# A change to a kernel

A Trainium2 kernel in raw Bass. Each change is traced through the code before it is run; then its result is given, and at the end why.

## The inputs

From the reference program:

~~~python
kernel_name = 'mk_vit_tower_cls_d2_tok_img256_r4_6039fd'
~~~

The reference program's inputs, by name, type and shape:

~~~text
x: float32 [32, 3, 128, 128]
cls_tok: float32 [1, 1, 64]
L0_tok_Wp: float32 [768, 64]
L0_tok_bp: float32 [64]
L0_tok_W1: float32 [2, 64]
L0_tok_b1: float32 [64]
L0_tok_W2: float32 [64, 64]
L0_tok_b2: float32 [64]
L0_attn_Wq: float32 [64, 512]
L0_attn_bq: float32 [512]
L0_attn_Wk: float32 [64, 512]
L0_attn_bk: float32 [512]
L0_attn_Wv: float32 [64, 512]
L0_attn_bv: float32 [512]
L0_attn_Wu: float32 [512, 64]
L0_attn_bu: float32 [64]
L0_ffn_Wr: float32 [64, 8]
L0_ffn_br: float32 [8]
L0_ffn_W1: float32 [8, 64, 64]
L0_ffn_b1: float32 [8, 64]
L0_ffn_g1: float32 [8, 64]
L0_ffn_be1: float32 [8, 64]
L0_ffn_m1: float32 [8, 64]
L0_ffn_v1: float32 [8, 64]
L0_ffn_W2: float32 [8, 64, 64]
L0_ffn_b2: float32 [8, 64]
L0_ffn_g2: float32 [8, 64]
L0_ffn_be2: float32 [8, 64]
L0_ffn_m2: float32 [8, 64]
L0_ffn_v2: float32 [8, 64]
L0_ffn_Wo: float32 [8, 64, 64]
L0_ffn_bo: float32 [8, 64]
L1_attn_p_ri: float32 [64, 2]
L1_attn_q_ri: float32 [64, 2]
L1_attn_lambda_ri: float32 [64, 2]
L1_attn_B_ri: float32 [64, 64, 2]
L1_attn_Ct_ri: float32 [64, 64, 2]
L1_attn_D: float32 [1, 1, 64]
L1_attn_log_step: float32 [64]
L1_ffn_gate_w: float32 [64, 8]
L1_ffn_gate_b: float32 [8]
L1_ffn_w1: float32 [8, 64, 256]
L1_ffn_b1: float32 [8, 256]
L1_ffn_w2: float32 [8, 256, 64]
L1_ffn_b2: float32 [8, 64]
~~~

## The kernel

This version passes the check below. Parts that the changes do not touch are left out, as marked.

~~~python
from contextlib import ExitStack
import numpy as np
import concourse.bass as bass
from concourse import mybir
B, CH, IMG, P = 32, 3, 128, 16
D = 64
NG = IMG // P
NPOS = NG * NG
L = NPOS + 1
KT = CH * P * P // 128
NH = 8
G = 4
GB = B // G
PAIRS = B // 2
NE = 8
# ... lines 16 to 23 stand in the diff
KW = D + L + 1
BCH = [(0, 7), (7, 7), (14, 6), (20, 6), (26, 6)]
F32 = mybir.dt.float32
BF16 = mybir.dt.bfloat16
U32 = mybir.dt.uint32
ALU = mybir.AluOpType
ACT = mybir.ActivationFunctionType
X = mybir.AxisListType.X
def shape_constants():
# ... lines 33 to 37 left out
    i, j = np.arange(128)[:, None] % 64, np.arange(64)[None]
    c128[:, 128 + L:192 + L] = np.where(j <= i, 0.0, -1.0e30)
    c128[:, 192 + L:] = i == j
    k = np.concatenate([np.full(D, -1), np.arange(L), [0]])
    ang = 2 * np.pi * ((l[:, None] * np.maximum(k, 0)[None]) % L) / L
# ... lines 43 to 53 stand in the diff
    for e in range(NE):
        sel[e, e // 2, 64 * (e % 2):64 * (e % 2) + 64] = 1.0
    return {"c128": c128, "cl": cl.astype(np.float32), "cr": cr.astype(np.float32), "cxy": xy.astype(np.float32),
            "csel": sel.reshape(NE, EP * 128).astype(np.float32)}
def build(nc, t, out):
    kd = nc.dram_tensor("kernel_windows", (L, D, L), F32, kind="Internal").ap()
    slots = nc.dram_tensor("expert_slots", (NE * SL, D), F32, kind="Internal").ap()
    yslots = nc.dram_tensor("expert_out", (NE * SL, D), F32, kind="Internal").ap()
    ctx = ExitStack()
    with ctx:
        def sb(name, shape, dt=F32):
            return ctx.enter_context(nc.sbuf_tensor(name, shape, dt))
        def sem(name):
            return ctx.enter_context(nc.semaphore(name))
        ps = ctx.enter_context(nc.psum_tensor("ps", [128, 8, 512], F32))
        rx = sb("rx", [128, NX * 2048])
        rxt = sb("rxt", [128, KT * 1024])
        rz = sb("rz", [128, 8192])
        rv = sb("rv", [128, 8192])
# ... lines 73 to 79 stand in the diff
        xr = [rv[:, 4096 + 2048 * i:6144 + 2048 * i].rearrange("p (k g n) -> p k g n", k=2, g=NG) for i in range(2)]
        g_w = rs[:, 0:32 * L].rearrange("p (h l) -> p h l", h=32)
        g_inv = rs[:, 32 * L:64 * L].rearrange("p (h l) -> p h l", h=32)
        g_winv = rs[:, 64 * L:96 * L].rearrange("p (h l) -> p h l", h=32)
# ... lines 84 to 91 left out
        xb = rv[:, 5120:5120 + NE * SC * D].rearrange("p (c d) -> p c d", d=D)
        yb = rv[:, 0:NE * SC * D].rearrange("p (c d) -> p c d", d=D)
        xe = rz[:, 0:NE * SL].rearrange("p (e s) -> p e s", e=NE)
        hm = [rz[:, 4096 + 768 * i:4864 + 768 * i].rearrange("p (f s) -> p f s", f=2) for i in range(2)]
        up = rx[:, 0:PAIRS * D].rearrange("p (c d) -> p c d", d=D)
# ... lines 97 to 104 stand in the diff
        c128 = sb("c128_sb", [128, 128 + L + 128])
# ... lines 106 to 115 stand in the diff
        ones = sb("ones", [1, 64])
        expo = sb("expo", [128, 2 * GB])
        hh = sb("hh", [L, B, D])
        uu = sb("uu", [L, B, D])
        bst = sb("bst", [L, 4 * G, GB, 6])
        ut = sb("ut", [128, B, L])
        lsum, ldif, lsqd, lmean, lvs, lrs = (sb(n, [L, 4 * B, k]) for n, k in (
            ("lsum", 2), ("ldif", 1), ("lsqd", 1), ("lmean", 1), ("lvs", 1), ("lrs", 1)))
        wp = sb("wp", [128, KT, D])
        w1t, w2t, bpt = sb("w1t", [3, D]), sb("w2t", [L, D]), sb("bpt", [1, D])
        rr, posb = sb("rr", [L, NPOS]), sb("posb", [NPOS, D])
# ... lines 127 to 135 left out
        bc = sb("bc", [128, 4, 32])
# ... lines 137 to 141 left out
        zeros = sb("zeros", [128, 256])
# ... lines 143 to 161 left out
        gwa = sb("gwa", [L, NE])
        ra = rs[0:L, 0:1536].rearrange("p (a n) -> p a n", a=6)
        ohb = sb("ohb", [L, 256], BF16)
        rb = rs[0:L, 1536:1536 + 12 * B].rearrange("p (a b) -> p a b", a=12)
        ixs, ixg = sb("ixs", [128, PAIRS], U32), sb("ixg", [128, PAIRS], U32)
        crow = sb("crow", [L, 2, B], U32)
        ics, icg, cc = sb("ics", [B, 1], U32), sb("icg", [B, 1], U32), sb("cc", [B, 1])
        cp_ = sb("cp_", [128, PAIRS])
        cl_in, ft_part = sem("cl_in"), sem("ft_part")
        cst_in, tok_in, qkv_in, s4_in, cls_in = (sem(n) for n in ("cst_in", "tok_in", "qkv_in", "s4_in", "cls_in"))
        bn_in, ffn_in, moe_in = sem("bn_in"), sem("ffn_in"), sem("moe_in")
        x_in = [sem(f"x_in{i}") for i in range(2 * CH)]
        wp_in = sem("wp_in")
        w2_zero = sem("w2_zero")
        set_v, set_p = sem("set_v"), sem("set_p")
        wt_done, wt_cp, mn_done, mn_cp = sem("wt_done"), sem("wt_cp"), sem("mn_done"), sem("mn_cp")
        r_done, r_cp, pos_done, pos_cp = sem("r_done"), sem("r_cp"), sem("pos_done"), sem("pos_cp")
        bt_done, bt_cp = sem("bt_done"), sem("bt_cp")
        bn_done, bn_cp, bn_pow, bn_ok = sem("bn_done"), sem("bn_cp"), sem("bn_pow"), sem("bn_ok")
        vstep = sem("vstep")
        g_exp, g_outer, g_shift, g_sq, g_recip, g_prod = (sem(n) for n in (
            "g_exp", "g_outer", "g_shift", "g_sq", "g_recip", "g_prod"))
        g_den, vab_ok, kk_done, kk_cp, at_ok, kx_done, kx_ok = (sem(n) for n in (
# ... lines 185 to 191 stand in the diff
        s_done, msk_ok, mx_ok, sub_ok, exp_ok, sum_ok, rc_ok, p_ok = (sem(n) for n in (
            "s_done", "msk_ok", "mx_ok", "sub_ok", "exp_ok", "sum_ok", "rc_ok", "p_ok"))
        pt_done, pt_cp, pv_done, bu_add, o_add = (sem(n) for n in ("pt_done", "pt_cp", "pv_done", "bu_add", "o_add"))
        ft_ok, lg_done, rt_exp, w_ok, wtt_done, wtt_cp, wb_done, wb_cp, bow_add = (sem(n) for n in (
            "ft_ok", "lg_done", "rt_exp", "w_ok", "wtt_done", "wtt_cp", "wb_done", "wb_cp", "bow_add"))
        l1_done, r1_ok, l2_done, r2_ok, wm_ok, l3_step, y3_cp, yt_done, y_add = (sem(n) for n in (
            "l1_done", "r1_ok", "l2_done", "r2_ok", "wm_ok", "l3_step", "y3_cp", "yt_done", "y_add"))
# ... lines 199 to 212 stand in the diff
            return x[:, GB * g:GB * g + GB]
        def pairs_of(x, a, g=0, n=B):
            return x[:, GB * g + a:GB * g + n:2]
# ... lines 216 to 228 left out
        def _(sp):
            sp.dma_start(c128[:, :], t["c128"]).then_inc(cst_in, 16)
            for c in range(2 * CH):
# ... lines 232 to 235 left out
                sp.dma_start(rx[:, q:q + 2048], src).then_inc(x_in[c], 16)
            sp.dma_start(cl[:, :], t["cl"]).then_inc(cl_in, 16)
            for j, name in enumerate(("v1", "g1", "b1", "m1", "be1", "v2", "g2", "b2", "m2", "be2")):
                sp.dma_start(bnr[EP * j:EP * j + EP, :],
# ... lines 240 to 247 stand in the diff
            sp.wait_ge(kk_done, 1)
# ... lines 249 to 262 left out
            sp.wait_ge(pv_done, PAIRS)
            sp.dma_start(cr, t["cr"]).then_inc(moe_in, 16)
            sp.dma_start(gwa[0:D, :], t["L1_ffn_gate_w"]).then_inc(moe_in, 16)
            sp.dma_start(gwa[D:L, :], t["L1_ffn_gate_b"].unsqueeze(0)).then_inc(moe_in, 16)
            sp.wait_ge(w1_zero, 1)
            sp.dma_start(w1e[0:D, :, :], t["L1_ffn_w1"].rearrange("e d f -> d e f")).then_inc(moe_in, 16)
            sp.dma_start(w1e[D:L, :, :], t["L1_ffn_b1"].unsqueeze(0)).then_inc(moe_in, 16)
            sp.dma_start(w2e[:, :, :, :], t["L1_ffn_w2"].rearrange("e (f p) d -> p e f d", p=128)).then_inc(moe_in, 16)
            sp.dma_start(b2e[:, :, :], t["L1_ffn_b2"].partition_broadcast(128)).then_inc(moe_in, 16)
# ... lines 272 to 299 stand in the diff
            po.dma_start(cxy[:, :], t["cxy"]).then_inc(tok_in, 16)
            po.dma_start(w1t[0:2, :], t["L0_tok_W1"]).then_inc(tok_in, 16)
            po.dma_start(w1t[2:3, :], t["L0_tok_b1"].unsqueeze(0)).then_inc(tok_in, 16)
            po.dma_start(w2t[0:D, :], t["L0_tok_W2"]).then_inc(tok_in, 16)
            po.dma_start(w2t[D:L, :], t["L0_tok_b2"].unsqueeze(0)).then_inc(tok_in, 16)
            po.dma_start(bpt[:, :], t["L0_tok_bp"].unsqueeze(0)).then_inc(tok_in, 16)
# ... lines 306 to 384 left out
            po.memset(xe[D:128, :, :], 0.0).then_inc(xe_one, 1)
            po.wait_ge(xe_one, 1)
            po.memset(xe[D:L, :, :], 1.0).then_inc(xe_one, 1)
            po.wait_ge(xe_one, 2)
            po.memset(w1e[D:128, :, :], 0.0).then_inc(w1_zero, 1)
            po.wait_ge(w1_zero, 1)
            for i, n in ((2 * G, 2), (2 * G + 2, 1), (2 * G + 3, 1), (3 * G, 2), (3 * G + 2, 2)):
                centre(i)
# ... lines 393 to 402 stand in the diff
            po.wait_ge(uc_in, 16)
            po.wait_ge(ic_in, 32)
            po.indirect_dma_start(out=slots, out_offset=bass.IndirectOffsetOnAxis(ap=ics[:, :], axis=0),
                                  in_=uc, in_offset=None, bounds_check=NE * SL - 1,
                                  oob_is_err=False).then_inc(sc_out, 16)
            po.wait_ge(y_out, 16 * NE)
            po.indirect_dma_start(out=yc, out_offset=None, in_=yslots,
                                  in_offset=bass.IndirectOffsetOnAxis(ap=icg[:, :], axis=0),
                                  bounds_check=NE * SL - 1, oob_is_err=False).then_inc(yc_in, 16)
# ... lines 412 to 418 stand in the diff
            for w, n in zip(wqkv, "qkv"):
                sc.dma_start(w[0:D, :], t[f"L0_attn_W{n}"]).then_inc(qkv_in, 16)
                sc.dma_start(w[D:L, :], t[f"L0_attn_b{n}"].unsqueeze(0)).then_inc(qkv_in, 16)
            sc.dma_start(wu[:, :, :], t["L0_attn_Wu"].rearrange("(h e) d -> e h d", h=NH)).then_inc(qkv_in, 16)
            def patches(c):
# ... lines 424 to 432 stand in the diff
                    if i == 0 and q == 0:
                        sc.wait_ge(set_p, N_SET_P)
                    b0 = GB * (i % G) + 4 * q
                    src = bank(turn_bank(i, q), 4 * L, D).rearrange("p (b l) -> p b l", b=4)
                    if attention:
                        sc.copy(ut[0:D, b0:b0 + 4, 1:L], src[:, :, 0:D])
                        sc.copy(ut[0:D, b0:b0 + 4, 0:1], src[:, :, D:L]).then_inc(ut_cp, 1)
                    else:
                        sc.copy(ut[0:D, b0:b0 + 4, :], src).then_inc(ut_cp, 1)
            def keys(g, h):
                sc.wait_ge(z_done, NH * g + h + 1)
                sc.copy(zz[g][:, :, h, :], bank(h % 2).rearrange("p (b j) -> p b j", b=GB)).then_inc(z_cp, 1)
            def values(g, q):
                sc.wait_ge(v_done, 4 * g + q + 1)
                b0 = GB * g + 2 * q
                sc.copy(vv[:, b0:b0 + 2].rearrange("p b h d -> p (b h d)"), bank(2)).then_inc(v_cp, 1)
            def expo_(p):
                sc.wait_ge(sub_ok, p + 1)
                sc.activation(sx[p % 3], sx[p % 3], ACT.Exp, scale=float(D) ** -0.5).then_inc(exp_ok, 1)
            def ptcopy(p):
# ... lines 453 to 455 left out
                sc.copy(pt[p % 2], bank(5)).then_inc(pt_cp, 1)
            patches(0)
            patches(1)
# ... lines 459 to 470 stand in the diff
            for q in range(4):
# ... lines 472 to 507 left out
            def mixed(c):
# ... lines 509 to 512 left out
                sc.copy(y3[c % 2][:, 0:n], bank(4 + c % 2, n)).then_inc(y3_cp, 1)
            steps = EP * len(BCH)
            for k in range(STEP3[-1] + 1):
# ... lines 516 to 521 left out
                if k == 5:
                    sc.wait_ge(rt_exp, 1)
                    sc.activation(rt[:, 8:16], bank(6, NE, L), ACT.Exp, bias=rt[:, 0:1],
# ... lines 525 to 552 stand in the diff
            def chain(ins):
                ins.then_inc(vstep, 1)
                steps[0] += 1
                ve.wait_ge(vstep, steps[0])
# ... lines 557 to 571 left out
            def scale(i):
                ve.wait_ge(ln_pow, variances(i))
                ve.wait_ge(ln_cen, i + 1)
                ve.tensor_tensor(grp(uu, i % G), grp(uu, i % G),
                                 lrs[:, GB * i:GB * i + GB, :].broadcast_to([L, GB, D]), ALU.mult).then_inc(ln_u, 1)
# ... lines 577 to 584 left out
            def patches(c):
                for r in (4 * c, 4 * c + 2):
# ... lines 587 to 599 stand in the diff
                patches(c)
            ve.wait_ge(pos_done, 1)
            ve.tensor_copy(posb[:, :], bank(7, D, NPOS)).then_inc(pos_cp, 1)
# ... lines 603 to 614 left out
            for i in range(6):
                ve.wait_ge(wt_done, i + 1)
# ... lines 617 to 623 stand in the diff
            x_re, x_im = bc[:, 2, :], bc[:, 3, :]
# ... lines 625 to 671 left out
            for g in range(2, 4):
                mean(g)
# ... lines 674 to 684 stand in the diff
            def rowmax(p):
# ... lines 686 to 688 left out
                ve.tensor_tensor(by_head(sx[p % 3]), by_head(bank(3 + p % 2)),
                                 cmask.unsqueeze(1).broadcast_to([128, NH, 64]), ALU.add).then_inc(msk_ok, 1)
                ve.wait_ge(msk_ok, p + 1)
                ve.tensor_reduce(mx[:, p % 3], by_head(sx[p % 3]), X, ALU.max).then_inc(mx_ok, 1)
                ve.wait_ge(mx_ok, p + 1)
                ve.tensor_tensor(by_head(sx[p % 3]), by_head(sx[p % 3]),
                                 mx[:, p % 3].unsqueeze(2).broadcast_to([128, NH, 64]), ALU.subtract).then_inc(sub_ok, 1)
# ... lines 696 to 837 left out
            mean(3 * G - 1)
# ... lines 839 to 847 stand in the diff
                                 bank(q, 512, L).rearrange("p (h b) -> p b h", h=16), ALU.add).then_inc(cv_add, 1)
# ... lines 849 to 853 left out
            mean(3 * G + 3)
# ... lines 855 to 919 stand in the diff
                chain(ve.tensor_scalar(r1, y, 0.0, 1.0e4, ALU.is_gt, ALU.mult))
                chain(ve.tensor_scalar(r2, y, 0.0, -1.0e4, ALU.is_lt, ALU.mult))
                chain(ve.tensor_tensor(r1, r1, r2, ALU.add))
                chain(ve.copy_predicated(r1, ok, y))
                ve.tensor_tensor(h, h, r1, ALU.add).then_inc(fin_ok, 1)
            ve.wait_ge(yc_in, 16)
            ve.wait_ge(icc_in, 16)
# ... lines 927 to 938 stand in the diff
                for k in range(2):
                    pe.wait_ge(xr_ok, 2 * c + k + 1)
                    for g in range(2):
                        r = 4 * c + 2 * k + g
                        if r >= 4:
                            pe.wait_ge(xt_ca if g else xt_cv, (r - 4) // 2 + 1)
# ... lines 945 to 970 stand in the diff
                    for j in range(4):
                        m = pe.transpose(bank(turn_bank(i, q), L, D, L * j), uu[:, GB * (i % G) + 4 * q + j, :],
                                         ident[0:L, 0:L])
                    m.then_inc(ut_done, 1)
            def keys(g, h):
                if h >= 2:
                    pe.wait_ge(z_cp, NH * g + h - 1)
                else:
                    pe.wait_ge(ut_cp, 2 * g + 2)
# ... lines 980 to 995 left out
            pe.matmul(bank(6, NPOS, D), w1t[:, :], cxy[:, :], start=True, stop=True).then_inc(r_done, 1)
            turn_patches(2)
            pe.wait_ge(r_cp, 1)
            pe.matmul(bank(7, D, NPOS), rr[:, :], w2t[:, :], start=True, stop=False)
# ... lines 1000 to 1007 stand in the diff
            pe.wait_ge(pos_cp, 1)
            pe.wait_ge(xt_cv, 12)
            pe.wait_ge(xt_ca, 12)
            for i in range(6):
                for j in range(4):
                    h = 4 * (i % 2) + j
# ... lines 1014 to 1025 stand in the diff
                if h % 4 == 3:
                    m.then_inc(mn_done, 1)
            for h in range(NH):
# ... lines 1029 to 1037 stand in the diff
                keys(0, 2 * q + 1)
# ... lines 1039 to 1045 stand in the diff
                for a in range(2):
                    b = 2 * p + a
                    m = pe.matmul(ps[D * a:D * a + D, 3 + p % 2, :], ut[:, b, 1:L],
                                  zz[b // GB][:, b % GB].rearrange("p h j -> p (h j)"), start=True, stop=True)
# ... lines 1050 to 1176 left out
            pe.wait_ge(ln_u, 3 * G)
# ... lines 1178 to 1180 left out
            for h in range(D):
                m = pe.matmul(bank(h // 16, B, L, B * (h % 16)), toep[:, h, :], uu[:, :, h], start=True, stop=True)
                if h % 16 == 15:
                    m.then_inc(cv_done, 1)
# ... lines 1185 to 1226 stand in the diff
                pe.wait_ge(f1_cv, e + 1)
                if e >= 2:
# ... lines 1229 to 1235 stand in the diff
                if e < NE:
# ... lines 1237 to 1239 left out
                if e >= 2:
# ... lines 1241 to 1246 stand in the diff
_INS = ["x", "cls_tok", "L0_tok_Wp", "L0_tok_bp", "L0_tok_W1", "L0_tok_b1", "L0_tok_W2", "L0_tok_b2",
# ... lines 1248 to 1268 left out
~~~

## The check

Each version is built for the chip and then run in the instruction-level simulator with its race detector on. The run must end, and the outputs must be finite and agree with the reference within bounds. A version can fail by a data race, a semaphore race, a deadlock, NaN or inf, wrong values, a read of memory that it has not written, or a refusal by the build. The simulator fills memory that was never written with NaN and refuses most reads of bytes that still belong to an earlier tile.

## Change 1, to the kernel above

~~~diff
--- before.py
+++ after.py
@@ -16,8 +16,9 @@
 EP = NE // 2
 F = 256
 CAP = -(-5 * B * L // (4 * NE))
-SL = 384
-SC = SL // 128
+SC = -(-CAP // 128)
+SP = -(-CAP // SC)
+SL = SC * SP
 DROP = 1.0e6
 LN_EPS, BN_EPS = 1e-5, 1e-3
 RSC = 2.0 ** -24
@@ -43,11 +44,10 @@
     used = (k >= 0)[None] / L
     pos = np.concatenate([np.arange(1, L), [0]])
     tri = (pos[:, None] <= pos[None]).astype(np.float64)
-    base = np.repeat(np.arange(NE) * SL, B)
-    chained = np.tile((np.arange(B) > 0) * 1.0, NE)
-    first = np.tile(NE - np.arange(NE), B)
+    chained = np.tile((np.arange(B // 2) > 0) * 1.0, NE)
+    first = np.tile(NE - np.arange(NE), B // 2)
     cl = np.concatenate([np.cos(ang) * used, np.sin(ang) * used, tau[:, None], tri], axis=1)
-    cr = np.tile(np.concatenate([base, chained, first]), (L, 1))
+    cr = np.tile(np.concatenate([chained, first]), (L, 1))
     n = np.arange(NPOS)
     xy = np.stack([n // NG / (NG - 1), n % NG / (NG - 1), np.ones(NPOS)])
     sel = np.zeros((NE, EP, 128))
@@ -73,7 +73,6 @@
         rs = sb("rs", [128, 3 * 32 * L])
         ximg = rx[:, :].rearrange("p (c y x) -> p c y x", c=NX, y=P)
         xt = rxt[:, :].rearrange("p (k b y x) -> p k b y x", k=KT, y=NG, x=NG)
-        et = rx[:, 2048:3072].rearrange("p (a n) -> p a n", a=2)
         zz = [r.rearrange("p (b h j) -> p b h j", b=GB, h=NH) for r in
               (rz[:, 0:4096], rz[:, 4096:8192], rx[:, 0:4096], rx[:, 4096:8192])]
         vv = rv[:, :].rearrange("p (b h d) -> p b h d", b=B, h=NH // 2)
@@ -97,8 +96,8 @@
         yg = rx[:, 1024:1024 + PAIRS * D].rearrange("p (c d) -> p c d", d=D)
         hp = rx[:, 2048:2048 + PAIRS * D].rearrange("p (c d) -> p c d", d=D)
         uc, yc, hc = (rx[0:B, 3072 + D * i:3072 + D * i + D] for i in range(3))
-        r1_, r2_ = (rx[:, 3328 + 256 * i:3584 + 256 * i] for i in range(2))
-        fin = rx[:, 3840:4096].bitcast(U32)
+        fin_, r1_, r2_ = (rx[:, 3328 + 384 * i:3712 + 384 * i] for i in range(3))
+        fin = fin_.bitcast(U32)
         w1e = rx[:, 8192:8192 + NE * F].rearrange("p (e f) -> p e f", e=NE)
         w2e = rxt[:, 4160:4160 + NE * 2 * D].rearrange("p (e f d) -> p e f d", e=NE, f=2)
         b2e = rxt[:, 5184:5184 + NE * D].rearrange("p (e d) -> p e d", e=NE)
@@ -106,10 +105,10 @@
         ident, ttab, cmask = c128[:, 0:128], c128[:, 128:128 + L], c128[:, 128 + L:192 + L]
         ident2 = c128[:, 192 + L:]
         cl = sb("cl_sb", [L, 2 * KW + 1 + L])
-        cr = rs[0:L, 2048:2048 + 3 * NE * B]
+        cr = rs[0:L, 2048:2048 + NE * B]
         o = 2 * KW + 1
         cosx, sinx, tau, tri = cl[:, 0:KW], cl[:, KW:2 * KW], cl[:, o - 1:o], cl[:, o:o + L]
-        ebase, chained, first = (cr[:, NE * B * i:NE * B * (i + 1)] for i in range(3))
+        chained, first = cr[:, 0:NE * B // 2], cr[:, NE * B // 2:]
         cxy = sb("cxy_sb", [3, NPOS])
         tribf = sb("tribf", [L, L], BF16)
         onebf = sb("onebf", [L, L], BF16)
@@ -185,7 +184,7 @@
             "g_den", "vab_ok", "kk_done", "kk_cp", "at_ok", "kx_done", "kx_ok"))
         kd_out, t_in, t_zero = sem("kd_out"), sem("t_in"), sem("t_zero")
         xr_ok, xt_done, xt_cv, xt_ca = sem("xr_ok"), sem("xt_done"), sem("xt_cv"), sem("xt_ca")
-        emb_done, et_cp, lt_done, h0_ok = sem("emb_done"), sem("et_cp"), sem("lt_done"), sem("h0_ok")
+        emb_done, h0_ok = sem("emb_done"), sem("h0_ok")
         ln_mean, ln_vs, ln_cen, ln_pow, ln_u = (sem(n) for n in ("ln_mean", "ln_vs", "ln_cen", "ln_pow", "ln_u"))
         ut_done, ut_cp = sem("ut_done"), sem("ut_cp")
         z_done, z_cp, v_done, v_cp = sem("z_done"), sem("z_cp"), sem("v_done"), sem("v_cp")
@@ -199,14 +198,14 @@
         cv_done, cv_add = sem("cv_done"), sem("cv_add")
         gt_done, gt_sub, gt_exp, oh_ok, pre_done, idx_ok, co_ok = (sem(n) for n in (
             "gt_done", "gt_sub", "gt_exp", "oh_ok", "pre_done", "idx_ok", "co_ok"))
+        ixg_ok = sem("ixg_ok")
         z_out, sc_out, xe_one, w1_zero = sem("z_out"), sem("sc_out"), sem("xe_one"), sem("w1_zero")
-        xb_in = [sem(f"xb_in{i}") for i in range(2)]
+        xb_in = [sem(f"xb_in{i}") for i in range(4)]
         xe_done, xe_cp, f1_done, f1_ca, f1_cv, f2_done, yb_ok, y_out = (sem(n) for n in (
             "xe_done", "xe_cp", "f1_done", "f1_ca", "f1_cv", "f2_done", "yb_ok", "y_out"))
         yg_in = [sem(f"yg_in{g}") for g in range(G)]
         yc_in, uc_in, hc_in, ic_in, icc_in = sem("yc_in"), sem("uc_in"), sem("hc_in"), sem("ic_in"), sem("icc_in")
         up_ok, hp_ok, fin_ok, o_out = sem("up_ok"), sem("hp_ok"), sem("fin_ok"), sem("o_out")
-        hm_zero, g_stat, gat_cp = sem("hm_zero"), sem("g_stat"), sem("gat_cp")
         def bank(i, n=512, rows=128, at=0):
             return ps[0:rows, i, at:at + n]
         def grp(x, g):
@@ -240,8 +239,7 @@
                              t["L0_ffn_" + name].rearrange("(p e) h -> p (e h)", e=2)).then_inc(bn_in, 16)
             sp.wait_ge(set_p, N_SET_P)
             for q in range(NE * SC // 4):
-                sp.dma_start(slots[512 * q:512 * q + 512, :].rearrange("(p c) d -> p (c d)", p=128),
-                             zeros[:, :]).then_inc(z_out, 16)
+                sp.dma_start(slots.rearrange("(p q c) d -> q p (c d)", p=SP, c=4)[q], zeros[0:SP, :]).then_inc(z_out, 16)
             sp.dma_start(wra[0:D, :], t["L0_ffn_Wr"]).then_inc(ffn_in, 16)
             sp.dma_start(wra[D:L, :], t["L0_ffn_br"].unsqueeze(0)).then_inc(ffn_in, 16)
             sp.dma_start(bof[:, :], t["L0_ffn_bo"]).then_inc(ffn_in, 16)
@@ -272,28 +270,29 @@
             sp.wait_ge(ln_u, 4 * G)
             sp.dma_start(uc, uu[D:L, :, :]).then_inc(uc_in, 16)
             sp.dma_start(hc, hh[D:L, :, :]).then_inc(hc_in, 16)
-            sp.wait_ge(idx_ok, 6)
+            sp.wait_ge(idx_ok, 5)
             sp.dma_start(ics[:, :], crow[D:L, 0, :]).then_inc(ic_in, 16)
+            sp.wait_ge(ixg_ok, 3)
             sp.dma_start(icg[:, :], crow[D:L, 1, :]).then_inc(ic_in, 16)
             sp.wait_ge(co_ok, 1)
-            sp.dma_start(cc[:, :], rb[D:L, 11, :]).then_inc(icc_in, 16)
+            sp.dma_start(cc[:, :], rb[D:L, 10, :]).then_inc(icc_in, 16)
             sp.wait_ge(sc_out, 16 * (PAIRS + 1))
-            for q in range(2):
-                n = NE * SC // 2
-                sp.dma_start(xb[:, n * q:n * q + n, :],
-                             slots[128 * n * q:128 * n * (q + 1), :].rearrange("(c p) d -> p c d", p=128)
+            for q in range(4):
+                n = NE // 4
+                sp.dma_start(xb[0:SP, SC * n * q:SC * n * (q + 1), :].rearrange("p (e c) d -> p e (c d)", e=n),
+                             slots[SL * n * q:SL * n * (q + 1), :].rearrange("(e p c) d -> p e (c d)", e=n, c=SC)[0:SP]
                              ).then_inc(xb_in[q], 16)
             for e in range(NE):
                 sp.wait_ge(yb_ok, e + 1)
-                sp.dma_start(yslots[SL * e:SL * e + SL, :].rearrange("(c p) d -> p c d", p=128),
-                             yb[:, SC * e:SC * e + SC, :]).then_inc(y_out, 16)
+                sp.dma_start(yslots[SL * e:SL * e + SL, :].rearrange("(p c) d -> p (c d)", c=SC)[0:SP],
+                             yb[0:SP, SC * e:SC * e + SC, :].rearrange("p c d -> p (c d)")).then_inc(y_out, 16)
             sp.wait_ge(fin_ok, 1)
             sp.dma_start(out[:, 0, :], hc).then_inc(o_out, 16)
-            for c in range(4):
+            for c, (p0, n) in enumerate(OCH):
                 sp.wait_ge(fin_ok, c + 2)
                 for a in range(2):
-                    sp.dma_start(out[GB * c + a:GB * c + GB:2, 1:L, :].rearrange("b l d -> l b d"),
-                                 hp[D * a:D * a + D, 4 * c:4 * c + 4, :]).then_inc(o_out, 16)
+                    sp.dma_start(out[2 * p0 + a:2 * (p0 + n):2, 1:L, :].rearrange("b l d -> l b d"),
+                                 hp[D * a:D * a + D, p0:p0 + n, :]).then_inc(o_out, 16)
             sp.wait_ge(o_out, 16 * 9)
         @block.gpsimd
         def _(po):
@@ -393,10 +392,11 @@
                 if n == 2:
                     centre(i + 1)
                 root(i, n)
-            po.wait_ge(idx_ok, 6)
             po.wait_ge(z_out, 16 * NE * SC // 4)
             po.wait_ge(up_ok, 2 * G)
             for c in range(PAIRS):
+                if c % (PAIRS // 2) == 0:
+                    po.wait_ge(idx_ok, 4 * c // PAIRS + 2)
                 po.indirect_dma_start(out=slots, out_offset=bass.IndirectOffsetOnAxis(ap=ixs[:, c:c + 1], axis=0),
                                       in_=up[:, c, :], in_offset=None, bounds_check=NE * SL - 1,
                                       oob_is_err=False).then_inc(sc_out, 16)
@@ -412,7 +412,7 @@
             for c in range(PAIRS):
                 po.indirect_dma_start(out=yg[:, c, :], out_offset=None, in_=yslots,
                                       in_offset=bass.IndirectOffsetOnAxis(ap=ixg[:, c:c + 1], axis=0),
-                                      bounds_check=NE * SL - 1, oob_is_err=False).then_inc(yg_in[c // 4], 16)
+                                      bounds_check=NE * SL - 1, oob_is_err=False).then_inc(yg_in[max(i for i in range(4) if OCH[i][0] <= c)], 16)
         @block.scalar
         def _(sc):
             sc.dma_start(wp[:, :, :], t["L0_tok_Wp"].rearrange("(k p) d -> p k d", p=128)).then_inc(wp_in, 16)
@@ -424,9 +424,6 @@
                 for r in (4 * c + 1, 4 * c + 3):
                     sc.wait_ge(xt_done, r + 1)
                     move_patches(sc, r).then_inc(xt_ca, 1)
-            def embedded(a):
-                sc.wait_ge(emb_done, a + 1)
-                sc.copy(et[:, a, :], bank(4)).then_inc(et_cp, 1)
             def turned(i, attention):
                 for q in range(2):
                     sc.wait_ge(ut_done, 2 * i + q + 1)
@@ -459,12 +456,10 @@
             sc.wait_ge(r_done, 1)
             sc.activation(rr[0:D, :], bank(6, NPOS, D), ACT.Relu).then_inc(r_cp, 1)
             patches(2)
-            embedded(0)
             sc.wait_ge(s4_in, 16 * N_S4)
             sc.activation(gg[:, :], lsb[:, :], ACT.Exp, scale=-1.0).then_inc(g_exp, 1)
             for c in range(3, 6):
                 patches(c)
-            embedded(1)
             sc.wait_ge(g_shift, 1)
             sc.activation(g_inv, g_w, ACT.Square).then_inc(g_sq, 1)
             turned(0, True)
@@ -525,28 +520,31 @@
                                   accum_out=rt[:, 1:2]).then_inc(rt_exp, 1)
                 if k in STEP3[1::2]:
                     mixed(STEP3[1::2].index(k))
+            def gate_exp(s):
+                sc.wait_ge(gt_sub, s + 1)
+                e_ = ra[:, 0, 128 * s:128 * s + 128]
+                sc.activation(e_, e_, ACT.Exp).then_inc(gt_exp, 1)
             for g in range(G):
                 turned(2 * G + g, False)
+                if g == 1:
+                    gate_exp(0)
             for g in range(G):
                 for a in range(2):
                     sc.copy(up[D * a:D * a + D, 4 * g:4 * g + 4, :],
                             pairs_of(uu[0:D], a, g, GB)).then_inc(up_ok, 1)
-            sc.wait_ge(gt_sub, 1)
-            sc.activation(ra[:, 0, :], ra[:, 0, :], ACT.Exp).then_inc(gt_exp, 1)
+            gate_exp(1)
             for a in range(2):
                 sc.copy(hp[D * a:D * a + D, :, :], pairs_of(hh[0:D], a)).then_inc(hp_ok, 1)
             sc.wait_ge(xe_one, 2)
             for e in range(NE + 1):
                 if e < NE:
                     sc.wait_ge(xe_done, e + 1)
-                    sc.copy(xe[0:D, e, 0:CAP], bank(e % 2, CAP, D)).then_inc(xe_cp, 1)
+                    sc.copy(xe[0:D, e, :], bank(e % 2, SL, D)).then_inc(xe_cp, 1)
                 if e >= 1:
                     sc.wait_ge(f1_done, 2 * e - 1)
                     if e >= 3:
                         sc.wait_ge(f2_done, e - 2)
-                    if e == 1:
-                        sc.wait_ge(hm_zero, 1)
-                    sc.activation(hm[(e - 1) % 2][:, 0, 0:CAP], bank(2, CAP), ACT.Relu).then_inc(f1_ca, 1)
+                    sc.activation(hm[(e - 1) % 2][:, 0, 0:SL], bank(2, SL), ACT.Relu).then_inc(f1_ca, 1)
         @block.vector
         def _(ve):
             steps = [0]
@@ -587,13 +585,15 @@
                     ve.wait_ge(xt_done, r + 1)
                     move_patches(ve, r).then_inc(xt_cv, 1)
             def tokens(g):
-                ve.wait_ge(lt_done, g + 1)
+                ve.wait_ge(emb_done, g + 1)
                 if g == 0:
                     ve.wait_ge(pos_cp, 1)
                     ve.wait_ge(cls_in, 32)
-                ve.tensor_tensor(grp(hh[0:NPOS], g), bank(5 - g % 2, 512, NPOS).rearrange("p (b d) -> p b d", b=GB),
-                                 posb[:, :].unsqueeze(1).broadcast_to([NPOS, GB, D]), ALU.add).then_inc(h0_ok, 1)
-                ve.wait_ge(h0_ok, g + 1)
+                for a in range(2):
+                    ve.tensor_tensor(pairs_of(hh[0:NPOS], a, g, GB),
+                                     ps[D * a:D * a + D, 5 - g % 2, 0:256].rearrange("p (b d) -> p b d", d=D),
+                                     posb[:, :].unsqueeze(1).broadcast_to([NPOS, GB // 2, D]), ALU.add).then_inc(h0_ok, 1)
+                ve.wait_ge(h0_ok, 2 * g + 2)
             rearranged(0)
             for c in range(3):
                 rearranged(c + 1)
@@ -617,7 +617,7 @@
                 ve.tensor_copy(wt[i // 2][:, 4 * (i % 2):4 * (i % 2) + 4, :],
                                bank(WTB[i], 4 * L, D).rearrange("p (h l) -> p h l", h=4)).then_inc(wt_cp, 1)
             ve.wait_ge(bt_done, 1)
-            ve.tensor_copy(bc[:, :, :], bank(5, 128).rearrange("p (a h) -> p a h", a=4)).then_inc(bt_cp, 1)
+            ve.tensor_copy(bc[:, :, :], bank(6, 128, 128, 270).rearrange("p (a h) -> p a h", a=4)).then_inc(bt_cp, 1)
             ve.wait_ge(bt_cp, 1)
             ve.wait_ge(s4_in, 16 * N_S4)
             u_re, u_im = bc[:, 0, :], bc[:, 1, :]
@@ -674,11 +674,11 @@
                 var(g)
             ve.memset(onebf[:, :], 1.0).then_inc(set_v, 1)
             ve.wait_ge(cl_in, 16)
-            ve.tensor_copy(tribf[:, :], tri).then_inc(set_v, 1)
+            ve.tensor_scalar(tribf[:, :], tri, -1.0, None, ALU.add).then_inc(set_v, 1)
             scale(2)
             scale(3)
             ve.wait_ge(g_den, 1)
-            ve.wait_ge(emb_done, 2)
+            ve.wait_ge(emb_done, G)
             ve.memset(toep[0:D, :, D:L], 0.0).then_inc(t_zero, 1)
             def by_head(x):
                 return x.rearrange("p (h j) -> p h j", h=NH)
@@ -839,9 +839,6 @@
             var(3 * G - 1)
             scale(3 * G - 2)
             scale(3 * G - 1)
-            for m in range(2):
-                q = ve.memset(hm[m][:, :, CAP:SL], 0.0)
-            q.then_inc(hm_zero, 1)
             for q in range(4):
                 ve.wait_ge(cv_done, q + 1)
                 ve.tensor_tensor(hh[:, :, 16 * q:16 * q + 16], hh[:, :, 16 * q:16 * q + 16],
@@ -855,65 +852,77 @@
             var(3 * G + 2, 2)
             for g in range(G):
                 scale(3 * G + g)
+            HB = B // 2
             def be(x):
                 return x.rearrange("p (b e) -> p b e", e=NE)
             def eb(x):
-                return x.rearrange("p (e b) -> p b e", b=B)
+                return x.rearrange("p (e b) -> p b e", b=HB)
             def over(x):
-                return x.unsqueeze(2).broadcast_to([L, B, NE])
-            gt = [ra[:, i, :] for i in range(6)]
-            gb_ = [rb[:, i, :] for i in range(12)]
-            ve.wait_ge(gt_done, 1)
+                return x.unsqueeze(2).broadcast_to([L, HB, NE])
+            best, total, share, prob, rank, place, base, row, last, kept, coef = (rb[:, i, :] for i in range(11))
+            def choice(s):
+                v = slice(HB * s, HB * s + HB)
+                e_, p_, hot = (ra[:, i, 128 * s:128 * s + 128] for i in range(3))
+                logit = bank(6 + s, 128, L)
+                ve.wait_ge(gt_done, s + 1)
+                chain(ve.tensor_reduce(best[:, v], be(logit), X, ALU.max))
+                ve.tensor_tensor(be(e_), be(logit), over(best[:, v]), ALU.subtract).then_inc(gt_sub, 1)
+                ve.wait_ge(gt_exp, s + 1)
+                chain(ve.tensor_reduce(total[:, v], be(e_), X, ALU.add))
+                chain(ve.reciprocal(share[:, v], total[:, v]))
+                chain(ve.tensor_tensor(be(p_), be(e_), over(share[:, v]), ALU.mult))
+                chain(ve.tensor_reduce(prob[:, v], be(p_), X, ALU.max))
+                chain(ve.tensor_tensor(be(p_), be(p_), over(prob[:, v]), ALU.is_equal))
+                chain(ve.tensor_tensor(be(p_), be(p_), be(first), ALU.mult))
+                chain(ve.tensor_reduce(rank[:, v], be(p_), X, ALU.max))
+                chain(ve.tensor_tensor(eb(hot), be(p_), over(rank[:, v]), ALU.is_equal))
+                ve.tensor_copy(ohb[:, 128 * s:128 * s + 128], hot).then_inc(oh_ok, 1)
+                chain(ve.tensor_scalar(base[:, v], rank[:, v], -float(SL), float(NE * SL), ALU.mult, ALU.add))
+            def places(s):
+                v = slice(HB * s, HB * s + HB)
+                hot, run, q = (ra[:, i, 128 * s:128 * s + 128] for i in range(2, 5))
+                ve.wait_ge(pre_done, 2 * s + 2)
+                chain(ve.tensor_tensor_scan(run, chained, bank(3 + 2 * s, 128, L), 0.0, ALU.mult, ALU.add))
+                if s:
+                    before = ra[:, 3, 0:128].rearrange("p (e b) -> p e b", b=HB)[:, :, HB - 1:HB]
+                    by_expert = run.rearrange("p (e b) -> p e b", b=HB)
+                    chain(ve.tensor_tensor(by_expert, by_expert, before.broadcast_to([L, NE, HB]), ALU.add))
+                chain(ve.tensor_tensor(q, run, bank(2 + 2 * s, 128, L), ALU.add))
+                chain(ve.tensor_tensor(q, q, hot, ALU.mult))
+                chain(ve.tensor_reduce(place[:, v], eb(q), X, ALU.add))
+                chain(ve.tensor_scalar(row[:, v], place[:, v], float(CAP) + 0.5, DROP, ALU.is_gt, ALU.mult))
+                chain(ve.tensor_tensor(row[:, v], row[:, v], place[:, v], ALU.add))
+                chain(ve.tensor_tensor(row[:, v], row[:, v], base[:, v], ALU.add))
+                for a in range(2):
+                    ve.tensor_scalar(ixs[D * a:D * a + D, HB // 2 * s:HB // 2 * (s + 1)],
+                                     row[0:D, HB * s + a:HB * s + HB:2], -1.0, None, ALU.add).then_inc(idx_ok, 1)
             ve.wait_ge(moe_in, 16 * 7)
-            chain(ve.tensor_reduce(gb_[0], be(bank(6, 256, L)), X, ALU.max))
-            ve.tensor_tensor(be(gt[0]), be(bank(6, 256, L)), over(gb_[0]), ALU.subtract).then_inc(gt_sub, 1)
-            ve.wait_ge(gt_exp, 1)
-            chain(ve.tensor_reduce(gb_[1], be(gt[0]), X, ALU.add))
-            chain(ve.reciprocal(gb_[2], gb_[1]))
-            chain(ve.tensor_tensor(be(gt[1]), be(gt[0]), over(gb_[2]), ALU.mult))
-            chain(ve.tensor_reduce(gb_[3], be(gt[1]), X, ALU.max))
-            chain(ve.tensor_tensor(be(gt[2]), be(gt[1]), over(gb_[3]), ALU.is_equal))
-            chain(ve.tensor_tensor(be(gt[2]), be(gt[2]), eb(first), ALU.mult))
-            chain(ve.tensor_reduce(gb_[4], be(gt[2]), X, ALU.max))
-            chain(ve.tensor_tensor(eb(gt[3]), be(gt[2]), over(gb_[4]), ALU.is_equal))
-            ve.tensor_copy(ohb[:, :], gt[3]).then_inc(oh_ok, 1)
-            chain(ve.tensor_tensor(gt[4], gt[3], ebase, ALU.mult))
-            chain(ve.tensor_reduce(gb_[5], eb(gt[4]), X, ALU.add))
-            ve.wait_ge(pre_done, 2)
-            chain(ve.tensor_copy(gt[4], bank(1, 256, L)))
-            chain(ve.tensor_tensor_scan(gt[5], chained, gt[4], 0.0, ALU.mult, ALU.add))
-            chain(ve.tensor_tensor(gt[5], gt[5], gt[4], ALU.subtract))
-            chain(ve.tensor_tensor(gt[5], gt[5], bank(0, 256, L), ALU.add))
-            chain(ve.tensor_tensor(gt[5], gt[5], gt[3], ALU.mult))
-            chain(ve.tensor_reduce(gb_[6], eb(gt[5]), X, ALU.add))
-            chain(ve.tensor_scalar(gb_[7], gb_[6], float(CAP) + 0.5, DROP, ALU.is_gt, ALU.mult))
-            chain(ve.tensor_tensor(gb_[8], gb_[6], gb_[7], ALU.add))
-            chain(ve.tensor_tensor(gb_[8], gb_[8], gb_[5], ALU.add))
+            for s in range(2):
+                choice(s)
+                places(s)
+            ve.tensor_scalar(crow[:, 0, :], row, -1.0, None, ALU.add).then_inc(idx_ok, 1)
+            chain(ve.tensor_scalar(last, place, float(CAP), -1.0, ALU.min, ALU.add))
             for a in range(2):
-                ve.tensor_scalar(ixs[D * a:D * a + D, :], pairs_of(gb_[8][0:D], a), -1.0, None, ALU.add).then_inc(idx_ok, 1)
-            ve.tensor_scalar(crow[:, 0, :], gb_[8], -1.0, None, ALU.add).then_inc(idx_ok, 1)
-            chain(ve.tensor_scalar(gb_[9], gb_[6], float(CAP), -1.0, ALU.min, ALU.add))
-            for a in range(2):
-                ve.tensor_tensor(ixg[D * a:D * a + D, :], pairs_of(gb_[9][0:D], a), pairs_of(gb_[5][0:D], a),
-                                 ALU.add).then_inc(idx_ok, 1)
-            ve.tensor_tensor(crow[:, 1, :], gb_[9], gb_[5], ALU.add).then_inc(idx_ok, 1)
-            chain(ve.tensor_scalar(gb_[10], gb_[6], float(CAP) + 0.5, None, ALU.is_lt))
-            ve.tensor_tensor(gb_[11], gb_[10], gb_[3], ALU.mult).then_inc(co_ok, 1)
+                ve.tensor_tensor(ixg[D * a:D * a + D, :], pairs_of(last[0:D], a), pairs_of(base[0:D], a),
+                                 ALU.add).then_inc(ixg_ok, 1)
+            ve.tensor_tensor(crow[:, 1, :], last, base, ALU.add).then_inc(ixg_ok, 1)
+            chain(ve.tensor_scalar(kept, place, float(CAP) + 0.5, None, ALU.is_lt))
+            ve.tensor_tensor(coef, kept, prob, ALU.mult).then_inc(co_ok, 1)
             ve.wait_ge(co_ok, 1)
             for a in range(2):
-                chain(ve.tensor_copy(cp_[D * a:D * a + D, :], pairs_of(gb_[11][0:D], a)))
+                chain(ve.tensor_copy(cp_[D * a:D * a + D, :], pairs_of(coef[0:D], a)))
             for e in range(NE + 1):
                 if e < NE:
                     ve.wait_ge(f1_done, 2 * e + 2)
                     if e >= 2:
                         ve.wait_ge(f2_done, e - 1)
-                    ve.tensor_scalar(hm[e % 2][:, 1, 0:CAP], bank(3, CAP), 0.0, None, ALU.max).then_inc(f1_cv, 1)
+                    ve.tensor_scalar(hm[e % 2][:, 1, 0:SL], bank(3, SL), 0.0, None, ALU.max).then_inc(f1_cv, 1)
                 if e >= 1:
                     ve.wait_ge(f2_done, e)
                     q = e - 1
-                    ve.tensor_tensor(yb[:, SC * q:SC * q + SC, :],
-                                     bank(4 + q % 2, SC * D).rearrange("p (c d) -> p c d", d=D),
-                                     b2e[:, q].unsqueeze(1).broadcast_to([128, SC, D]), ALU.add).then_inc(yb_ok, 1)
+                    ve.tensor_tensor(yb[0:SP, SC * q:SC * q + SC, :],
+                                     bank(4 + q % 2, SC * D, SP).rearrange("p (c d) -> p c d", d=D),
+                                     b2e[0:SP, q].unsqueeze(1).broadcast_to([SP, SC, D]), ALU.add).then_inc(yb_ok, 1)
             def guarded(h, y, probability, ok, r1, r2):
                 chain(ve.tensor_tensor(y, y, probability, ALU.mult))
                 chain(ve.tensor_scalar(ok, y, 0.0, 0.0, ALU.mult, ALU.is_equal))
@@ -927,12 +936,12 @@
             ve.wait_ge(hc_in, 16)
             ve.wait_ge(hp_ok, 2)
             guarded(hc, yc, cc[:, 0:1].broadcast_to([B, D]), fin[0:B, 0:D], r1_[0:B, 0:D], r2_[0:B, 0:D])
-            for c in range(4):
-                ve.wait_ge(yg_in[c], 16 * 4)
-                v = slice(4 * c, 4 * c + 4)
+            for c, (p0, n) in enumerate(OCH):
+                ve.wait_ge(yg_in[c], 16 * n)
+                v = slice(p0, p0 + n)
                 ve.wait_ge(fin_ok, c + 1)
-                guarded(hp[:, v, :], yg[:, v, :], cp_[:, v].unsqueeze(2).broadcast_to([128, 4, D]),
-                        *(x.rearrange("p (c d) -> p c d", c=4) for x in (fin, r1_, r2_)))
+                guarded(hp[:, v, :], yg[:, v, :], cp_[:, v].unsqueeze(2).broadcast_to([128, n, D]),
+                        *(x[:, 0:n * D].rearrange("p (c d) -> p c d", c=n) for x in (fin, r1_, r2_)))
         @block.tensor
         def _(pe):
             def turn_patches(c):
@@ -945,26 +954,18 @@
                         for x in range(4):
                             m = pe.transpose(bank(r % 4, 128, 128, 128 * x), xr[c % 2][:, k, 4 * g + x, :], ident)
                         m.then_inc(xt_done, 1)
-            def embed(a):
-                pe.wait_ge(xt_cv, 6 * a + 6)
-                pe.wait_ge(xt_ca, 6 * a + 6)
-                if a:
-                    pe.wait_ge(h0_ok, 2)
-                for k in range(KT):
-                    for q in range(2):
-                        m = pe.matmul(ps[D * q:D * q + D, 4, :], wp[:, k, :],
-                                      xt[:, k, GB * q:GB * q + GB].rearrange("p b y x -> p (b y x)"),
-                                      start=(k == 0), stop=(k == KT - 1))
+            def embed(g):
+                pe.wait_ge(xt_cv, 6 * (g // 2) + 6)
+                pe.wait_ge(xt_ca, 6 * (g // 2) + 6)
+                if g >= 2:
+                    pe.wait_ge(h0_ok, 2 * (g - 1))
+                for r in range(GB // 2):
+                    for k in range(KT):
+                        for a in range(2):
+                            m = pe.matmul(ps[D * a:D * a + D, 5 - g % 2, D * r:D * r + D],
+                                          xt[:, k, GB * (g % 2) + 2 * r + a].rearrange("p y x -> p (y x)"), wp[:, k, :],
+                                          start=(k == 0), stop=(k == KT - 1))
                 m.then_inc(emb_done, 1)
-            def turn_tokens(g):
-                pe.wait_ge(et_cp, g // 2 + 1)
-                if g >= 2:
-                    pe.wait_ge(h0_ok, g - 1)
-                q = D * (g % 2)
-                for b in range(GB):
-                    m = pe.transpose(bank(5 - g % 2, D, NPOS, D * b), et[q:q + D, g // 2, NPOS * b:NPOS * b + NPOS],
-                                     ident[q:q + D, q:q + D])
-                m.then_inc(lt_done, 1)
             def turn_norm(i):
                 pe.wait_ge(ln_u, i + 1)
                 for q in range(2):
@@ -1000,8 +1001,7 @@
             pe.matmul(bank(7, D, NPOS), ones[:, :], bpt[:, :], start=False, stop=True).then_inc(pos_done, 1)
             pe.wait_ge(wp_in, 16)
             embed(0)
-            for g in range(2):
-                turn_tokens(g)
+            embed(1)
             for c in range(3, 6):
                 turn_patches(c)
             pe.wait_ge(qkv_in, 16 * 7)
@@ -1014,12 +1014,12 @@
                     m = pe.transpose(bank(WTB[i], L, D, L * j), wqkv[i // 2][:, D * h:D * h + D], ident[0:L, 0:L])
                 m.then_inc(wt_done, 1)
             pe.wait_ge(s4_in, 16 * N_S4)
-            pe.wait_ge(h0_ok, 1)
             for i in range(4):
-                m = pe.transpose(bank(5, 32, 128, 32 * i),
+                m = pe.transpose(bank(6, 32, 128, 270 + 32 * i),
                                  bct[:, i // 2, :, :, i % 2].rearrange("p a n -> p (a n)"), ident[0:32, 0:32])
             m.then_inc(bt_done, 1)
-            embed(1)
+            embed(2)
+            embed(3)
             pe.wait_ge(wt_cp, 6)
             for h in range(NH):
                 m = pe.matmul(bank(6 + h // 4, L, L, L * (h % 4)), wt[1][:, h, :], wt[0][:, h, :], start=True, stop=True)
@@ -1029,9 +1029,6 @@
                 m = pe.matmul(bank(2, D, L, D * h), wt[2][:, h, :], wu[:, h, :], start=True, stop=True)
             m.then_inc(mn_done, 1)
             turn_norm(0)
-            pe.wait_ge(bt_cp, 1)
-            for g in range(2, 4):
-                turn_tokens(g)
             pe.wait_ge(mn_cp, 3)
             for q in range(4):
                 keys(0, 2 * q)
@@ -1039,7 +1036,7 @@
                 values(0, q)
             def scores(p):
                 if p == 0:
-                    pe.wait_ge(h0_ok, G)
+                    pe.wait_ge(h0_ok, 2 * G)
                 if p >= 2:
                     pe.wait_ge(msk_ok, p - 1)
                 pe.wait_ge(z_cp, NH * (p // 4) + NH)
@@ -1185,42 +1182,47 @@
             pe.wait_ge(cv_add, 4)
             pe.wait_ge(y_add, len(BCH))
             pe.wait_ge(moe_in, 16 * 7)
+            def turn_last(g):
+                if g:
+                    pe.wait_ge(ut_cp, 2 * (2 * G + g))
+                pe.wait_ge(ln_u, 3 * G + g + 1)
+                for q in range(2):
+                    for j in range(4):
+                        m = pe.transpose(bank(q, L, D, L * j), uu[:, GB * g + 4 * q + j, :], ident[0:L, 0:L])
+                    m.then_inc(ut_done, 1)
             def gate(g):
                 pe.wait_ge(ut_cp, 2 * (2 * G + g) + 2)
-                for b in range(GB * g, GB * g + GB):
-                    m = pe.matmul(bank(6, NE, L, NE * b), ut[0:L, b, :], gwa[:, :], start=True, stop=True)
-                if g == G - 1:
+                for b in range(GB):
+                    m = pe.matmul(bank(6 + g // 2, NE, L, NE * (GB * (g % 2) + b)), ut[0:L, GB * g + b, :], gwa[:, :],
+                                  start=True, stop=True)
+                if g % 2:
                     m.then_inc(gt_done, 1)
-            for g in range(G + 1):
-                if g < G:
-                    if g:
-                        pe.wait_ge(ut_cp, 2 * (2 * G + g))
-                    pe.wait_ge(ln_u, 3 * G + g + 1)
-                    for q in range(2):
-                        for j in range(4):
-                            m = pe.transpose(bank(q, L, D, L * j), uu[:, GB * g + 4 * q + j, :], ident[0:L, 0:L])
-                        m.then_inc(ut_done, 1)
-                if g >= 1:
-                    gate(g - 1)
+            for s in range(2):
+                for g in (2 * s, 2 * s + 1):
+                    turn_last(g)
+                for g in (2 * s, 2 * s + 1):
+                    gate(g)
             pe.wait_ge(set_v, 2)
-            pe.wait_ge(oh_ok, 1)
-            pe.matmul(bank(0, 256, L), tribf[:, :], ohb[:, :], start=True, stop=True).then_inc(pre_done, 1)
-            pe.matmul(bank(1, 256, L), onebf[:, :], ohb[:, :], start=True, stop=True).then_inc(pre_done, 1)
-            pe.wait_ge(idx_ok, 6)
+            for s in range(2):
+                pe.wait_ge(oh_ok, s + 1)
+                hot = ohb[:, 128 * s:128 * s + 128]
+                pe.matmul(bank(2 + 2 * s, 128, L), tribf[:, :], hot, start=True, stop=True).then_inc(pre_done, 1)
+                pe.matmul(bank(3 + 2 * s, 128, L), onebf[:, :], hot, start=True, stop=True).then_inc(pre_done, 1)
+            pe.wait_ge(idx_ok, 5)
+            pe.wait_ge(co_ok, 1)
             def turn_slots(e):
-                pe.wait_ge(xb_in[e // (NE // 2)], 16)
+                pe.wait_ge(xb_in[e // (NE // 4)], 16)
                 if e >= 2:
                     pe.wait_ge(xe_cp, e - 1)
                 for c in range(SC):
-                    n = min(128, CAP - 128 * c)
-                    m = pe.transpose(bank(e % 2, n, D, 128 * c), xb[0:n, SC * e + c, :], ident[0:n, 0:n])
+                    m = pe.transpose(bank(e % 2, SP, D, SP * c), xb[0:SP, SC * e + c, :], ident[0:SP, 0:SP])
                 m.then_inc(xe_done, 1)
             def up_(e):
                 pe.wait_ge(xe_cp, e + 1)
                 for f in range(2):
                     if e:
                         pe.wait_ge(f1_cv if f else f1_ca, e)
-                    pe.matmul(bank(2 + f, CAP), w1e[:, e, 128 * f:128 * f + 128], xe[:, e, 0:CAP],
+                    pe.matmul(bank(2 + f, SL), w1e[:, e, 128 * f:128 * f + 128], xe[:, e, :],
                               start=True, stop=True).then_inc(f1_done, 1)
             def down(e):
                 pe.wait_ge(f1_ca, e + 1)
@@ -1229,7 +1231,7 @@
                     pe.wait_ge(yb_ok, e - 1)
                 for c in range(SC):
                     for f in range(2):
-                        m = pe.matmul(bank(4 + e % 2, D, 128, D * c), hm[e % 2][:, f, 128 * c:128 * c + 128],
+                        m = pe.matmul(bank(4 + e % 2, D, SP, D * c), hm[e % 2][:, f, SP * c:SP * c + SP],
                                       w2e[:, e, f, :], start=(f == 0), stop=(f == 1))
                 m.then_inc(f2_done, 1)
             for e in range(NE + 2):
@@ -1241,6 +1243,7 @@
                     down(e - 2)
 WTB = (0, 1, 2, 3, 6, 7)
 STEP3 = (9, 10, 12, 13, 15, 16, 18, 19, 21, 22)
+OCH = ((0, 5), (5, 5), (10, 4), (14, 2))
 TURN2 = (13, 14, 17)
 NX = 5
 N_S4, N_FFN, N_SET_P = 11, 8, 10
~~~

### Trace

1. Hunks in order.
- Constants: CAP = ceil(10400/32) = 325, SC = 3, SP = 109, SL = 327 (was 384). `base` leaves `cr`, which is now 256 wide.
- Views: `et` is gone; `fin_`, `r1_`, `r2_` take rx 3328..4480. `cr` is rs 2048..2304, with `chained` and `first` 128 each.
- Semaphores: `et_cp`, `lt_done`, `hm_zero`, `g_stat`, `gat_cp` removed; `ixg_ok` and two more `xb_in` added.
- SP: slot zeroing, xb loads, yslots stores, index transfers, output chunks by OCH.
- Pool: scatter waits per half; `yg_in` chosen by OCH.
- Scalar: no `embedded`, `gate_exp` split in two, xe and hm widths now SL.
- Vector: `tokens` reads embeddings directly, bc is read from bank 6 at 270, tribf = tri-1, no hm memset, routing in halves.
- PE: `embed(g)` into banks 5/4, `turn_tokens` removed, bt in bank 6, gates in banks 6/7, prefixes in banks 2..5, slot tiles of 109.

2. Slot geometry. NE*SL = 2616 = 109*6*4, so `"(p q c) d -> q p (c d)"` gives six [109, 256] pieces matching `zeros[0:SP, :]`; `z_out` reaches 96 as awaited. For xb, 2*327 = 2*109*3. Row 3p+c of an expert lands in xb[p, 3e+c], is transposed to column 109c+p, comes back at partition p, chunk c, and is stored at row 3p+c. The permutation is undone. Bank widths are 327 and 192 columns. Every slot, rows 325 and 326 included, is zeroed.

3. hm without its memset. `down` reads columns up to 109*3 = 327; both relu writes cover 0:327, inside the 384-wide view. The scalar engine loses `hm_zero`, but it waits `f1_done`, which PE raises only after `idx_ok` 5 from the vector queue. Written and ordered.

4. Embedding. lhsT is [128, 64 positions] and rhs is wp [128, 64]. The image index is 8*(g%2)+2r+a, at most 15, and xt holds 16. The two `a` groups use different quadrants, and each r finishes before the next `start` clears the bank's bits, so no partial sum is lost. embed(2) into bank 5 waits `h0_ok` 2 (tokens(0) done); embed(3) into bank 4 waits 4 (tokens(1) done). xt is refilled only after `xt_done` from transposes queued behind embed(1), and the Trainium skill's tensor engine page says matmuls complete in program order. `emb_done` is raised to G before toep is cleared.

5. tokens. With a=1, PSUM partitions 64..127 are added to posb at partition 0. One input is PSUM and one is SBUF, so the two-SBUF-input quadrant condition does not arise. hh images 8g+a by 2 match matmul columns 64r. `scores` waits `h0_ok` 8, the new total.

6. Who now orders bank 6? PE runs six groups of four weight transposes with `WTB = (0, 1, 2, 3, 6, 7)`, so i=4 writes bank 6 columns 0..259, partitions 0..63. Then it waits only `s4_in` and issues `pe.transpose(bank(6, 32, 128, 270 + 32 * i)` for i=0..3: columns 270..397, all 128 partitions. The vector engine waits `wt_done` 5 and copies `bank(WTB[i], 4 * L, D)`, which is bank 6 columns 0..259. The bytes are disjoint, but bank and quadrants 0 and 1 are the same. The first PE wait on that copy is `pe.wait_ge(wt_cp, 6)`, after bt, embed(2) and embed(3). Nothing orders the bt writes against the vector read of i=4.

7. Is the other direction ordered? After `wt_cp` 6 the vector engine goes on to read bc from `bank(6, 128, 128, 270)` as soon as `bt_done` is 1. PE, released by the same `wt_cp` 6, writes `bank(6 + h // 4, L, L, L * (h % 4))` for h=0..3 into bank 6. The old `pe.wait_ge(bt_cp, 1)` came before turn_tokens(2) and guarded bank 5; it is removed, and none stands before these matmuls. So this is a second unordered write and read in one bank. The Trainium skill's PSUM page says a TensorE write and a VectorE read in one bank and quadrant at once collide even at disjoint columns, and that the guard must be by bank and quadrant. Whether they meet in time depends on the schedule: embed(2) and embed(3) are 96 matmuls and may hold PE back for step 7, but do nothing for step 6.

8. Routing arithmetic. run is the inclusive scan over 16 images; adding (tri-1) times hot gives the exclusive total plus the prefix. For s=1, `before` is column 15 per expert of half 0, in ra row 3, still intact. base = SL*(8-rank), and rank is NE-e, so base is SL*e. Eleven names match `range(11)`; coef is row 10, as the cc transfer uses. Values stay exact in bf16 and fp32.

9. Routing waits. `idx_ok` runs 2, 4, 5; Pool waits 2 at c=0 and 4 at c=8; SP waits 5. ixg is covered for Pool by `ic_in` 32, whose second transfer follows `ixg_ok` 3. Cycle check: scalar gate_exp(0) needs gt_sub 1, needing gt_done 1, needing gate(1), needing ut_cp 20, already raised by turned(9). PE then proceeds to turn_last(2) and (3) independently of `places`. pre_done 2 needs only oh_ok 1. No cycle. Gates and prefixes use separate banks per half, so PE writes there avoid vector reads.

10. Tail. OCH covers 5+5+4+2 = 16 pairs; `yg_in` waits 16*n. 5*64 = 320 fits 384. Output images 2*p0+a by 2 are right, and o_out is 9 transfers. rx 4096..4480 was zz[3], long finished; lines 84 to 91 are left out, so another tenant there cannot be excluded.

11. Weighing. Values, counts and waits elsewhere close. What stays open is bank 6: bt transposes against the weight copy, then the bank 6 matmuls against the bc copy, with no semaphore between. The byte ranges are disjoint, so a checker that compares only bytes, or only simultaneous accesses, could let it through. By the bank rule it is a conflict. The forecast is a PSUM bank conflict, with real doubt.

Verdict before the run: it fails with a data race (chance of passing: 47 in 100).

### Result

The version failed with a data race.

~~~text
PsumBankConflict: PSUM bank conflict (core 0): DVE READ(ps) and the earlier PE WRITE(ps) both use PSUM bank 6, partitions 0-31, and nothing orders them: the earlier instruction is PE instruction #223 and engine DVE is only synchronized with PE instructions through #215.
Prior Instruction I-2269 :  PE Matmult out=[dt.float32@ps_set+3438:[[4096, 128], [1, 32]]] in=[dt.float32@c128_sb_set:[[321, 32], [1, 32]], dt.float32@rz_set+3873:[[8192, 32], [2, 128]]] start_tensor_calc=True stop_tensor_calc=True is_transpose=True tile_size=(32, 128) tile_position=(0, 0)  update:S[bt_done]++1
Current Instruction I-1030 : DVE TensorCopy wait:S[wt_done]>=5 out=[dt.float32@rz_set+3088:[[8192, 64], [1, 260]]] in=[dt.float32@ps_set+3072:[[4096, 64], [1, 260]]]  update:S[wt_cp]++1
~~~

## Trying a fix

Steps 6 and 7 found it. Address 3438 is 6 * 512 + 366, the i=3 `bt` transpose that raises `bt_done`; the `wt_done` 5 copy reads from 3072, bank 6 column 0. PE needs `wt_cp` 5 before those transposes and `bt_cp` 1 before the `mn` matmuls.

~~~diff
--- before.py
+++ after.py
@@ -1015,4 +1015,5 @@
                 m.then_inc(wt_done, 1)
             pe.wait_ge(s4_in, 16 * N_S4)
+            pe.wait_ge(wt_cp, 5)
             for i in range(4):
                 m = pe.transpose(bank(6, 32, 128, 270 + 32 * i),
@@ -1022,4 +1023,5 @@
             embed(3)
             pe.wait_ge(wt_cp, 6)
+            pe.wait_ge(bt_cp, 1)
             for h in range(NH):
                 m = pe.matmul(bank(6 + h // 4, L, L, L * (h % 4)), wt[1][:, h, :], wt[0][:, h, :], start=True, stop=True)
~~~

The fifth weight copy leaves bank 6 before the first `bt` write, and the `bc` copy leaves it before the first `mn` matmul. Columns and counts stay. The new risk is a deadlock if the left-out vector lines before the weight copies wait for PE work behind `bt`; the old order makes that unlikely. A second fault may remain in the rx views or in the routing's banks, whose other tenants are partly unprinted. Chance of passing: 73 in 100.

The patched version passed the check.

The run confirms that the two waits satisfy the check and that the feared deadlock, a guess at left-out vector lines, does not occur; the patched version was not run on a chip. It cures the fault. The transposes, and embed(2) and embed(3) queued behind them, give up their overlap with the fifth weight copy. No run tested the `bt_cp` wait alone, so its need rests on step 7.

## Why change 1 failed

The deciding rule, from the message and the Trainium skill's PSUM page, is that TensorE and VectorE accesses to one bank and quadrant need an order whatever the columns.

In the passing kernel the `bt` transposes wrote bank 5, which is not in `WTB`, behind `pe.wait_ge(h0_ok, 1)`, and `pe.wait_ge(bt_cp, 1)` held back `turn_tokens(2)`, a later writer of bank 5.

A chip can be harmed: the page reports `PSUM_COLLISION` and mostly wrong read data when the two overlap in time. Whether they overlap here is not run.

The trace in hindsight. The forecast was right, and step 6 decided it with the exact pair in the message.

Step 9 is false in "pre_done 2 needs only oh_ok 1": PE also waits `set_v` 2, and gate(3), earlier in its queue, waits `ut_cp` 24. Scalar raises that after gate_exp(0), which needs only `gt_sub` 1, so the finding of no cycle still holds.

The result settles the doubt in step 11 whether disjoint columns would be let through: they were not.

Step 7's second pair, the bc copy against the later bank 6 matmuls, has no order in the printed lines and was not reported. Whether it was unordered rests on left-out lines: `embed(3)` waits `h0_ok` 4, which `tokens(1)` raises, and the place of `tokens(1)` in the vector queue is not printed. If it stands behind the bc copy, that wait already ordered the pair. The patched version orders it in any case with `pe.wait_ge(bt_cp, 1)`.

Step 10 left rx tenants in the left-out lines open; the patched version's pass reported no fault there.

To carry over. When a PSUM scratch result is moved into free columns of another bank, list every other engine's pending read or write of that bank in the quadrants that the new result touches, and find what orders each against the new write. Do the same for the new result's read and the accesses by other engines that follow it. Disjoint columns do not remove the need for an order; disjoint quadrants do.
